# A change to a kernel

A Trainium2 kernel in raw Bass. Each change is traced through the code before it is run; then its result is given, and at the end why.

## The inputs

From the reference program:

~~~python
kernel_name = 'mk_lm_tower_d2_tok_ids512_r4_0f3d0c'
~~~

The reference program's inputs, by name, type and shape:

~~~text
x: int32 [4, 512]
L0_tok_emb_table: float32 [16, 89]
L0_tok_proj_w: float32 [528, 39]
L0_tok_proj_b: float32 [39]
L0_attn_W_q: float32 [8, 128, 64]
L0_attn_W_k: float32 [8, 128, 64]
L0_attn_W_v: float32 [8, 128, 64]
L0_attn_W_o: float32 [8, 64, 128]
L0_ffn_router_w: float32 [128, 4]
L0_ffn_router_b: float32 [4]
L0_ffn_enc_w1: float32 [4, 128, 256]
L0_ffn_enc_b1: float32 [4, 256]
L0_ffn_enc_w2: float32 [4, 256, 256]
L0_ffn_enc_b2: float32 [4, 256]
L0_ffn_enc_g: float32 [4, 256]
L0_ffn_enc_beta: float32 [4, 256]
L0_ffn_attn_in_w: float32 [4, 256, 768]
L0_ffn_attn_in_b: float32 [4, 768]
L0_ffn_attn_out_w: float32 [4, 256, 256]
L0_ffn_attn_out_b: float32 [4, 256]
L0_ffn_lstm_wi_f: float32 [4, 256, 1024]
L0_ffn_lstm_wh_f: float32 [4, 256, 1024]
L0_ffn_lstm_b_f: float32 [4, 1024]
L0_ffn_lstm_wi_b: float32 [4, 256, 1024]
L0_ffn_lstm_wh_b: float32 [4, 256, 1024]
L0_ffn_lstm_b_b: float32 [4, 1024]
L0_ffn_sig_w1: float32 [4, 512, 256]
L0_ffn_sig_b1: float32 [4, 256]
L0_ffn_sig_w2: float32 [4, 256, 256]
L0_ffn_sig_b2: float32 [4, 256]
L0_ffn_tan_w1: float32 [4, 512, 256]
L0_ffn_tan_b1: float32 [4, 256]
L0_ffn_tan_w2: float32 [4, 256, 256]
L0_ffn_tan_b2: float32 [4, 256]
L0_ffn_dec_w1: float32 [4, 256, 256]
L0_ffn_dec_b1: float32 [4, 256]
L0_ffn_dec_w2: float32 [4, 256, 128]
L0_ffn_dec_b2: float32 [4, 128]
L0_ffn_dec_g: float32 [4, 128]
L0_ffn_dec_beta: float32 [4, 128]
L1_attn_A_log: float32 [64]
L1_attn_B_mat: float32 [64, 128]
L1_attn_C_mat: float32 [128, 64]
L1_attn_D_vec: float32 [128]
L1_attn_dt_w: float32 [1, 128]
L1_attn_dt_b: float32 [1]
L1_attn_gamma: float32 [128]
L1_attn_beta: float32 [128]
L1_ffn_W1: float32 [128, 128]
L1_ffn_b1: float32 [128]
L1_ffn_W2: float32 [128, 128]
L1_ffn_b2: float32 [128]
~~~

## The kernel

This version passes the check below. Parts that the changes do not touch are left out, as marked.

~~~python
import concourse.bass as bass
from concourse import mybir
from contextlib import ExitStack
import numpy as np
F32 = mybir.dt.float32
BF16 = mybir.dt.bfloat16
F32R = mybir.dt.float32r
I32 = mybir.dt.int32
ALU = mybir.AluOpType
ACT = mybir.ActivationFunctionType
AX = mybir.AxisListType
P = 128
B, S, D = 4, 512, 128
TOK = B * S
TILES = TOK // P
# ... lines 16 to 24 left out
E, DM, NH, DH = 4, 256, 16, 16
# ... lines 26 to 29 left out
    at, out = 0, {}
# ... lines 31 to 35 left out
ATT, ATT_W = columns(("aow", KH * DM), ("wi", 2 * KH * G4))
POST, POST_W = columns(("sw1", 2 * KH * DM), ("tw1", 2 * KH * DM), ("sw2", KH * DM), ("tw2", KH * DM),
                       ("dw1", KH * DM), ("dw2", KH * D))
COLS = {n: KH * i for i, n in enumerate(("eb1", "eg", "ebeta", "qb", "kb", "aob", "sb1", "tb1", "sb2", "tb2", "db1"))}
BLOCKS = G4 // P
COLS["lb"] = KH * len(COLS)
COLS_W = COLS["lb"] + 2 * BLOCKS
# ... lines 43 to 61 left out
class Core:
    def __init__(self, nc, ctx):
        self.nc, self.ctx = nc, ctx
        self.bank = [ctx.enter_context(nc.psum_tensor(f"bank{i}", [P, 512], F32)) for i in range(8)]
        self.h = self.sb(ctx, "h", [P, TILES, D])
        self.xn = self.sb(ctx, "xn", [P, TILES, D])
        self.xT = self.sb(ctx, "xT", [P, TOK])
        self.ident = self.sb(ctx, "ident", [P, P])
        self.route = self.sb(ctx, "route", [P, TILES, E])
    def sb(self, ctx, name, shape, dt=F32):
        return ctx.enter_context(self.nc.sbuf_tensor(name, shape, dt))
    def sems(self, tag, names):
        made = [self.stage.enter_context(self.nc.semaphore(f"{tag}_{n}")) for n in names.split()]
        self.made += made
        return made
    def run(self, stage, d):
        self.made = []
        with ExitStack() as self.stage:
            stage(self, d)
            clear_signals(self.nc, self.made)
def embed(core, d):
    nc = core.nc
    half = BF // 2 * VOCAB
    with ExitStack() as ctx:
# ... lines 86 to 103 left out
        loaded, zeroed, placed, cast, hot, dft_done, squared, summed, mag_ready, enc_done, enc_ready, h_done, h_kept = \
            core.sems("em", "loaded zeroed placed cast hot dft squared summed mag enc encr h kept")
        with nc.Block() as block:
            @block.sync
            def _(sp):
# ... lines 109 to 114 left out
                sp.dma_start(table[:, 0:D_EMB], d["emb_table"]).then_inc(placed, 16)
                sp.dma_start(bias[:, D_EMB:D], d["proj_b"].unsqueeze(0)).then_inc(placed, 16)
# ... lines 117 to 140 left out
            def _(pe):
# ... lines 142 to 154 left out
                pe.wait_ge(placed, 32)
# ... lines 156 to 174 left out
def layer_norm(core, tag):
    nc = core.nc
    with ExitStack() as ctx:
# ... lines 178 to 184 left out
        with nc.Block() as block:
# ... lines 186 to 201 left out
            def _(act):
                act.wait_ge(var_done, 1)
                nc.scalar.activation(std[:], var[:], ACT.Sqrt).then_inc(std_done, 1)
                for g in range(4):
                    act.wait_ge(turned, g + 1)
                    nc.scalar.activation(core.xT[:, g * 512:(g + 1) * 512], core.bank[g][:], ACT.Copy).then_inc(kept, 1)
# ... lines 208 to 215 left out
def causal_attention(core, d):
# ... lines 217 to 223 left out
    with ExitStack() as ctx:
# ... lines 225 to 254 left out
        with nc.Block() as block:
# ... lines 256 to 265 left out
            def _(pe):
                def project(i):
# ... lines 268 to 270 left out
                    if n < 2 * PAIRS_IN:
                        side, n = divmod(n, PAIRS_IN)
                        nc.tensor.matmul(bank[i % 8][:], w[:, side, n * P:(n + 1) * P], core.xT[:, b * S:(b + 1) * S],
                                         start=True, stop=True).then_inc(projected, 1)
                    else:
                        t = b * BT + n - 2 * PAIRS_IN
                        nc.tensor.matmul(bank[i % 8][:], core.xT[:, t * P:(t + 1) * P], w[:, 2], start=True,
                                         stop=True).then_inc(projected, 1)
                def score(u):
# ... lines 280 to 283 left out
                    lo, hi = qt * P, (qt + 1) * P
                    for head in range(2):
                        rows = slice(head * ADK, (head + 1) * ADK)
                        nc.tensor.matmul(bank[SCORE_BANKS[u % 2][head]][:, 0:hi], qT[rows, n, b * S + lo:b * S + hi],
                                         kT[rows, n, b * S:b * S + hi], start=True, stop=False)
                    for part in range(2):
                        for head in range(2):
                            rows = slice(head * ADK, (head + 1) * ADK)
                            last = nc.tensor.matmul(bank[SCORE_BANKS[u % 2][head]][:, lo:hi], fold16[rows, part, 0],
                                                    fold16[rows, part, 1], start=False, stop=part == 1)
                    last.then_inc(scored, 1)
                def turn(pair, piece):
# ... lines 296 to 306 left out
                    for head in range(2):
                        for kt in range(BT):
# ... lines 309 to 311 left out
                            for qt in range(kt, BT):
                                lo = at + (qt - kt) * P
                                last = nc.tensor.transpose(bank[TURN_BANKS[piece]][:, lo:lo + P],
# ... lines 315 to 341 left out
                for step in range(ALL + 1):
# ... lines 343 to 345 left out
                    if step > 0:
                        turn(step - 1, A0)
                        turn(step - 1, B0)
                        turn(step - 1, A13)
# ... lines 350 to 352 left out
                    if step > 0:
                        turn(step - 1, B13)
                        turn(step - 1, AB2)
# ... lines 356 to 366 left out
            def _(dve):
# ... lines 368 to 415 left out
                for b in range(B):
                    dve.wait_ge(o_mm, b + 1)
                    hb = core.h[:, b * BT:(b + 1) * BT]
                    nc.vector.tensor_tensor(hb, bank[b][:].rearrange("p (t d) -> p t d", d=D), hb, ALU.add
                                            ).then_inc(o_kept, 1)
            @block.scalar
            def _(act):
                def keep_projection(i):
                    act.wait_ge(projected, i + 1)
                    scale = float(ADK) ** -0.5 if projection(i)[1] < PAIRS_IN else 1.0
                    nc.scalar.activation(projected_to(i), bank[i % 8][:], ACT.Copy, scale=scale).then_inc(kept_a, 1)
# ... lines 427 to 436 left out
                def keep_turned(pair, piece):
# ... lines 438 to 440 left out
                    nc.scalar.activation(pT[:, pair % 2, piece], bank[TURN_BANKS[piece]][:], ACT.Copy
                                         ).then_inc(turn_kept_a, 1)
                def keep_values(pair):
                    b, n = divmod(pair, PAIRS_IN)
                    act.wait_ge(valued, pair + 1)
                    nc.scalar.activation(qT[:, n, b * S:(b + 1) * S], bank[6][:], ACT.Copy).then_inc(out_kept, 1)
# ... lines 447 to 464 left out
def router(core, d):
    nc = core.nc
    with ExitStack() as ctx:
# ... lines 468 to 476 left out
        with nc.Block() as block:
# ... lines 478 to 482 left out
            def _(pe):
                pe.wait_ge(loaded, 32)
                for t in range(TILES):
                    last = nc.tensor.matmul(core.bank[0][:, t * E:(t + 1) * E], core.xT[:, t * P:(t + 1) * P], rw[:],
# ... lines 487 to 510 left out
def experts_encode(core, d):
    nc, bank = core.nc, core.bank
    with ExitStack() as ctx:
# ... lines 514 to 539 left out
        def weight(s, name, part, lo, n):
            width = {"ew1": DM, "ew2": DM, "qkv": 3 * DM}[name]
            at = ENC[name] + part * width + lo
# ... lines 543 to 549 left out
        with nc.Block() as block:
            @block.sync
            def _(sp):
                def load_expert(e):
                    half = e % 2
                    for lo, hi, signal in ((0, ENC["ew2"], ew1_in), (ENC["ew2"], ENC["qkv"], ew2_in),
                                           (ENC["qkv"], ENC_W, qkv_in)):
                        sp.dma_start(w[:, half, lo:hi], d["w_encode"][e, :, lo:hi]).then_inc(signal[half], 16)
                        if lo == 0:
                            sp.dma_start(cols[:, half], d["cols"][e]).then_inc(vectors_in[half], 16)
                            for n, name in enumerate(("eb2", "vb")):
# ... lines 561 to 589 left out
            def _(pe):
                def encode1(b):
# ... lines 592 to 595 left out
                    for m in range(KH):
                        nc.tensor.matmul(bank[m][:], weight(b, "ew1", 0, m * P, P), core.xT[:, b % B * S:(b % B + 1) * S],
# ... lines 598 to 719 left out
            def _(act):
# ... lines 721 to 730 left out
                def first_part(b, side):
# ... lines 732 to 734 left out
                    nc.scalar.activation(parts[:, b % 2, side, 0], qk[:, side], ACT.Copy).then_inc(part1[side], 1)
                def second_parts(b):
                    for side in (1, 0):
                        act.wait_ge(rested[side], b + 1)
                        nc.scalar.activation(parts[:, b % 2, side, 1], rest[:, side], ACT.Copy
# ... lines 740 to 767 left out
ZX_STEPS = 16
SLABS = E * B
PARTS = 3
PIECES, PIECE = 2 * (E // 2) * KH, 2 * G4
SHARE = 512
SHARES = PIECES * PIECE // SHARE
# ... lines 774 to 783 stand in the diff
    RING_END = RING * BT * S * 2
    with ExitStack() as ctx:
        w = core.sb(ctx, "bw", [P, ATT_W - KH * G4])
        wi = (core.zx_first[:, 0].rearrange("p g n t -> p (g n t)"), w[:, ATT["wi"]:])
        cols = core.sb(ctx, "bcols", [P, COLS_W])
# ... lines 789 to 798 left out
        on = core.xn[:, 0:BT * NH * DH // D].rearrange("p t d -> p (t d)").rearrange(
            "p (t h r) -> p t h r", t=BT, h=NH)
        oT = core.xT[:, 0:KH * S].rearrange("p (k n) -> p k n", k=KH)
        aT = core.xT[:, KH * S:2 * KH * S].rearrange("p (k n) -> p k n", k=KH)
        zs = (core.zs_first, core.zx_second[:].rearrange("p w g n t -> p (w g) n t"))
# ... lines 804 to 838 left out
        with nc.Block() as block:
            @block.sync
            def _(sp):
                def load_heads(slab, half):
                    heads = slice(half * NH // 2, (half + 1) * NH // 2)
                    for side, dst in ((0, qp), (1, kp)):
                        for n, pair in enumerate(PAIRS):
# ... lines 846 to 852 left out
                def load_in_weights(e, way):
                    lo, hi = (ATT["wi"] + (way + n) * KH * G4 for n in range(2))
                    sp.dma_start(wi[way], d["w_attend"][e, :, lo:hi]).then_inc(wi_in[way], 16)
                def load_columns(e):
                    sp.dma_start(cols[:], d["cols"][e]).then_inc(cols_in, 16)
                def store_products(slab, way):
                    sp.wait_ge(z_kept, NH * slab + BLOCKS * (way + 1))
# ... lines 860 to 874 left out
                def load_parts(lo, hi):
                    sp.dma_start(core.parts[:, lo:hi], d["wh_parts"][:, lo:hi]).then_inc(parts_in, 16)
                def load_first_products(way):
                    chunk = (0, S // ZX_STEPS - 1)[way]
                    at = chunk * ZX_STEPS * BLOCKS
                    sp.wait_ge(z_stored[way], 16 * (SLABS - 1))
                    for e in range(E):
                        blocks = min(B, SLABS - 1 - e * B)
                        sp.dma_start(core.zx_first[:, way, e * B:e * B + blocks].rearrange("p g n t -> p g (n t)"),
                                     d["zx"][way, e, 0:blocks, :, at:at + ZX_STEPS * BLOCKS].rearrange("b p n -> p b n")
                                     ).then_inc(zx_first_in, 16)
                def copy_first_products(way):
                    chunk = (0, S // ZX_STEPS - 1)[way]
                    sp.wait_ge(z_kept, NH * (SLABS - 1) + BLOCKS * (way + 1))
# ... lines 889 to 897 left out
                for slab in range(SLABS + 1):
# ... lines 899 to 922 left out
                    if 0 < slab < SLABS:
# ... lines 924 to 927 left out
                        if slab % B == 0 and slab < SLABS:
                            sp.wait_ge(z_mm, NH * (slab - 1) + BLOCKS)
# ... lines 930 to 934 left out
                sp.wait_ge(z_mm, NH * (SLABS - 1) + BLOCKS)
# ... lines 936 to 943 left out
            def _(pe):
# ... lines 945 to 1012 left out
                def product(slab, n, k):
                    way, block = divmod(n, BLOCKS)
# ... lines 1015 to 1028 left out
                for j in range(LAST_STEP):
                    slab, at = turned_in(j)
                    made, first, end = products_of(j)
# ... lines 1032 to 1045 left out
                    elif end > first:
                        for k in range(KH):
                            product(made, first, k)
# ... lines 1049 to 1066 left out
                    elif end > first + 1:
                        for k in range(KH):
                            product(made, end - 1, k)
# ... lines 1070 to 1079 left out
            def _(dve):
# ... lines 1081 to 1096 left out
                def keep_product(slab, n):
                    way, block = divmod(n, BLOCKS)
# ... lines 1099 to 1103 left out
                    nc.vector.tensor_scalar(zs[way][:, :, block],
                                            product_bank(slab, n)[:].rearrange("p (c t) -> p c t", t=ZX_STEPS),
# ... lines 1106 to 1109 left out
                for j in range(LAST_STEP + 1):
                    slab, at = turned_in(j)
                    earlier, first_before, end_before = products_of(j - 1)
                    made, first, end = products_of(j)
# ... lines 1114 to 1122 left out
                    if end > first:
                        keep_product(made, first)
# ... lines 1125 to 1136 left out
            def _(pool):
                def split(j):
# ... lines 1139 to 1170 left out
                for j in range(HEADS):
                    split(j)
# ... lines 1173 to 1177 left out
            def _(act):
                def keep_rows(j):
                    act.wait_ge(rows_mm, j + 1)
                    nc.scalar.activation(qp[KROWS:KROWS + 3, j % NH], bank[5][KROWS:KROWS + 3, :], ACT.Copy
# ... lines 1182 to 1188 left out
                def keep_values(g):
# ... lines 1190 to 1192 left out
                    nc.scalar.activation(o[:, g % 4], bank[6][:], ACT.Copy).then_inc(o_kept, 1)
                def keep_divided(slab, k):
# ... lines 1195 to 1197 left out
                    nc.scalar.activation(oT[:, k], turn_bank(slab, k)[:], ACT.Copy).then_inc(oT_kept, 1)
# ... lines 1199 to 1230 left out
CHAINS = ((0, 0), (1, 0), (0, 1), (1, 1))
# ... lines 1232 to 1236 left out
HS_STEPS = 32
TURN = 2 * HS_STEPS
def recurrence(core, d):
    nc, bank = core.nc, core.bank
    chains = len(CHAINS)
    pairs = E // 2
    with ExitStack() as ctx:
        parts = core.parts[:].rearrange("p (w g k n e q c) -> p w g k n e q c", w=2, g=pairs, k=KH, n=PARTS, e=2, q=QUARTERS)
        zx = (core.zx_first, core.zx_second)
        hs = core.sb(ctx, "lhs", [P, 2, 2, KH, E * B, HS_STEPS])
        tz = core.sb(ctx, "ltz", [P, chains, BLOCKS * SLOT])
        half = core.sb(ctx, "lhalf", [P, chains, 2, BLOCKS, ROWS_OF_8])
# ... lines 1249 to 1266 left out
            return core.sems("ls", " ".join(f"{name}{x}" for x in range(chains)))
        (made, turned, paired, summed, gated, multiplied, celled, tanhed, stated, rest1, ready, placed) = (
            four(n) for n in ("made", "turned", "paired", "summed", "gated", "multiplied", "celled", "tanhed", "stated", "rest1",
                              "ready", "placed"))
        zx_in = [core.sems("ls", "zxin00 zxin01"), core.sems("ls", "zxin10 zxin11")]
# ... lines 1272 to 1286 stand in the diff
                with pe.Fori(0, S // PE_STEPS) as turn:
                    for i in range(PE_STEPS):
                        for x, (way, g) in enumerate(CHAINS):
                            pe.wait_ge(ready[x], PE_STEPS * turn + i + 1)
# ... lines 1291 to 1299 left out
                            last.then_inc(made[x], 1)
            @block.vector
            def _(dve):
                def turn_products(x, t):
                    dve.wait_ge(made[x], t + 1)
                    nc.vector.transpose(tz[:, x].rearrange("p (n w) -> p n w", w=SLOT)[:, :, 0:32],
                                        bank[x][:, 0:256].rearrange("p (n c) -> p n c", n=BLOCKS)).then_inc(turned[x], 1)
                def sum_pairs(x, t):
                    dve.wait_ge(placed[x], t + 1)
                    dve.wait_ge(turned[x], t + 1)
                    rows = tz[:, x].rearrange("p (n m r) -> p m n r", n=BLOCKS, r=ROWS_OF_8)
# ... lines 1311 to 1365 left out
            def _(pool):
# ... lines 1367 to 1382 left out
                for way in range(2):
                    for buf in range(2):
                        pool.sem_inc(hs_out[way][buf], 1)
                def keep_state(x, i):
                    way, g = CHAINS[x]
                    at = i % HS_STEPS if way == 0 else HS_STEPS - 1 - i % HS_STEPS
                    out = hs[:, way, i // HS_STEPS % 2, :, 8 * g:8 * g + 8, at]
                    return nc.gpsimd.tensor_tensor(out.rearrange("p k (e b) -> p k e b", e=2), units(gate[:, x, 2]),
                                                   units(tc[:, x]), ALU.mult)
                def place_input(x, i):
                    way, g = CHAINS[x]
                    at = i % ZX_STEPS if way == 0 else ZX_STEPS - 1 - i % ZX_STEPS
                    rows = tz[:, x].rearrange("p (n w) -> p n w", n=BLOCKS)[:, :, 32:32 + ROWS_OF_8]
                    nc.gpsimd.tensor_copy(rows, zx[i // ZX_STEPS % 2][:, way, 8 * g:8 * g + 8, :, at].rearrange(
                        "p r n -> p n r")).then_inc(placed[x], 1)
                for t in range(S):
                    for x, (way, g) in enumerate(CHAINS):
                        if t % ZX_STEPS == 0 and g == 0 and t > 0:
                            chunk = t // ZX_STEPS
                            pool.wait_ge(zx_in[way][chunk % 2], 16 * ((chunk + 1) // 2))
                        if t % HS_STEPS == 1 and g == 0:
                            pool.wait_ge(hs_out[way][t // HS_STEPS % 2], 16 * (t // TURN) + 1)
                        pool.wait_ge(tanhed[x], t + 1)
                        keep_state(x, (t - 1) % TURN)
                        place_input(x, t)
# ... lines 1408 to 1413 stand in the diff
                    for x, (w, g) in enumerate(CHAINS):
                        if w == way:
                            sp.wait_ge(placed[x], steps)
                def store_and_load(turn, more):
                    for c in range(TURN // ZX_STEPS):
                        for way in range(2):
# ... lines 1420 to 1437 stand in the diff
    nc, bank = core.nc, core.bank
    STEPS = E * B
    Y_BANK = 2
    HALVES = B // 2
    IN, OWN, OUT = range(3)
    HIGH, LOW = range(2)
    PRODUCTS = ((HIGH, HIGH), (HIGH, LOW), (LOW, HIGH))
    SPLIT_W = POST["dw2"]
    SPLIT = 512
    BESIDE = 2
    TURN_BANKS = {IN: (4, 5, 3, 4), OUT: (7, 6, 0, 1)}
# ... lines 1449 to 1460 stand in the diff
        gt = core.sb(ctx, "cgt", [P, 4, S])
        g = core.sb(ctx, "cg", [P, KH, S])
        g_parts = core.sb(ctx, "cgparts", [P, 2, KH, S], F32R)
        d1 = core.sb(ctx, "cd1", [P, KH, S])
# ... lines 1465 to 1487 left out
        sg = core.sb(ctx, "ssg", [P, TILES, D])
        hbeta = core.sb(ctx, "shbeta", [P, TILES, D])
        h2 = core.sb(ctx, "sh2", [P, TILES, D])
        mw = core.sb(ctx, "fw", [P, 2, P])
        wm = core.sb(ctx, "fwm", [P, 2, P])
# ... lines 1493 to 1499 stand in the diff
        norm_std = core.sb(ctx, "nstd", [P, 3, TILES])
        norm_rstd = core.sb(ctx, "nrstd", [P, 3, TILES])
        shift = core.sb(ctx, "nshift", [P, TILES])
        (tail_in, masked, wide_ready, a_exp, a_ready, dtu_mm, sig_done, dt_done, da_done, dbu_done, scanned, beta_added,
         y2_mm, normed_beside, centred, h2_done, hb_done, mixed1, acted, mixed2, finished, stored) = core.sems(
            "tl", "in masked wide aexp aready dtumm sig dt da dbu scanned betaadded ymm beside centred h2 hb mix1 acted mix2 "
# ... lines 1506 to 1509 left out
        (hid_mm, hid_kept, gate_mm, gate_kept, product, d1_mm, d1_kept, y_mm,
# ... lines 1511 to 1514 left out
        (mem_in, mem_high, mem_low, sw_high, sw_low, tw_high, tw_low, rest_high, rest_low, hid_high, hid_low, g_high,
         g_low) = core.sems("ea", "memin memhigh memlow swhigh swlow twhigh twlow resthigh restlow hidhigh hidlow ghigh "
                                  "glow")
        sw_in, tw_in, rest_in = core.sems("ea", "sw tw rest")
        dw2_in, vectors_in = (core.sems("ea", f"{n}0 {n}1") for n in ("dw2", "vec"))
        def weight(name, part, k, m):
            at = POST[name] + k * DM + m * P
# ... lines 1522 to 1527 left out
        with nc.Block() as block:
            @block.sync
            def _(sp):
                def load_tail():
                    for dst, src in ((bT, d["B_T"]), (dtw, d["dt_w"]), (alog, d["A_log"]), (cT, d["C_T"]),
                                     (dtb, d["dt_b"].partition_broadcast(P)), (diag, d["D_diag"]),
                                     (gamma, d["gamma"].partition_broadcast(P)), (beta, d["beta"].partition_broadcast(P)),
                                     (mw, d["mix_w"]), (keep, d["tril_T"]), (b1, d["mix_b1"]),
# ... lines 1536 to 1549 stand in the diff
                    sp.dma_start(rows[:, e % 2], d["rows"][e, ROWS["db2"]:ROWS_W].partition_broadcast(P)
                                 ).then_inc(vectors_in[e % 2], 16)
                    sp.dma_start(dw2[:, e % 2], d["w_after"][e, :, SPLIT_W:POST_W]).then_inc(dw2_in[e % 2], 16)
                def load_first_weights(e):
                    load_weights(e, 0, POST["tw1"], sw_in, sw_low, 2)
# ... lines 1555 to 1565 stand in the diff
                load_tail()
                for s in range(2, STEPS):
                    load_states(s)
                    if s % B == 1 and 1 < s // B + 1 < E:
                        e = s // B + 1
                        sp.wait_ge(y_mm, B * (e - 1))
                        sp.wait_ge(summed, BT * B * (e - 1))
                        load_first_weights(e)
                        load_later_weights(e)
                        load_vectors(e)
                for b in range(B):
                    sp.wait_ge(finished, b + 1)
                    sp.dma_start(d["out"].rearrange("(t p) d -> p t d", p=P)[:, b * BT:(b + 1) * BT],
                                 result[:, b * BT:(b + 1) * BT]).then_inc(stored, 16)
# ... lines 1580 to 1592 stand in the diff
                    high, low = (parts[:, part, at:at + SPLIT] for part in (HIGH, LOW))
                    nc.gpsimd.tensor_copy(high, w[:, at:at + SPLIT]).then_inc(high_done, 1)
# ... lines 1595 to 1608 stand in the diff
                def split_decoder_weights(e):
                    if e > 0:
                        pool.wait_ge(d1_mm, KH * B * e)
                    split_columns(POST["dw1"], rest_high, rest_low, 3 * e + 3)
# ... lines 1613 to 1619 stand in the diff
                        split_hidden_weights(s // B)
                        split_gate_weights(s // B)
                pool.wait_ge(tail_in, TAIL_LOADS * 16)
                nc.gpsimd.tensor_copy(dtw_wide[:], dtw[:, 0:1].broadcast_to([P, NST])).then_inc(wide_ready, 1)
                nc.gpsimd.tensor_tensor(wm[:], mw[:], keep[:].unsqueeze(1).broadcast_to([P, 2, P]), ALU.mult
                                        ).then_inc(masked, 1)
                for b in range(B):
                    of = slice(b * BT, (b + 1) * BT)
                    pool.wait_ge(summed, BT * (STEPS - B + b + 1))
                    nc.gpsimd.tensor_tensor(hbeta[:, of], core.h[:, of], beta[:].unsqueeze(1).broadcast_to([P, BT, D]),
                                            ALU.add).then_inc(beta_added, 1)
                for b in range(B):
                    of = slice(b * BT, (b + 1) * BT)
                    pool.wait_ge(h2_done, BT * (b + 1))
                    nc.gpsimd.tensor_tensor(hb[:, of], h2[:, of], b2[:].unsqueeze(1).broadcast_to([P, BT, D]),
                                            ALU.add).then_inc(hb_done, 1)
            @block.tensor
            def _(pe):
                def hidden(s):
                    for m in range(4):
# ... lines 1640 to 1643 left out
                        for k in range(4):
                            if m == 0:
                                pe.wait_ge(mem_low, 4 * s + k + 1)
                            for of_w, of_x in PRODUCTS:
                                last = nc.tensor.matmul(
                                    bank[4 + m][:], weight(("sw1", "tw1")[m // 2], of_w, k, m % 2),
                                    mem_parts[:, s % 2, of_x, k], start=k == 0 and (of_w, of_x) == PRODUCTS[0],
                                    stop=k == 3 and (of_w, of_x) == PRODUCTS[-1])
                        last.then_inc(hid_mm, 1)
# ... lines 1653 to 1682 left out
                def decode2(s):
                    pe.wait_ge(gate_kept, min(4 * (s + 1) + 1, 4 * STEPS))
# ... lines 1685 to 1687 left out
                    for t in range(BT):
                        for k in range(KH):
                            last = nc.tensor.matmul(bank[Y_BANK][:, t * D:(t + 1) * D], d1[:, k, t * P:(t + 1) * P],
                                                    dw2[:, s // B % 2, k * D:(k + 1) * D], start=k == 0,
                                                    stop=k == KH - 1)
                    last.then_inc(y_mm, 1)
                for s in range(STEPS):
# ... lines 1695 to 1700 left out
                def turn(norm, b):
# ... lines 1702 to 1707 left out
                    if norm == IN:
                        if b < 2:
                            pe.wait_ge(hid_kept, 4 * STEPS)
                        elif b == 2:
                            pe.wait_ge(gate_kept, 4 * STEPS)
# ... lines 1713 to 1726 left out
                def steps_and_inputs(b):
                    half = slice(b % 2 * NST, (b % 2 + 1) * NST)
                    x = core.xT[:, b * S:(b + 1) * S]
                    pe.wait_ge(n_kept[IN], b + 1)
                    if b == 0:
                        pe.wait_ge(hid_kept, 4 * STEPS)
                        pe.wait_ge(wide_ready, 1)
                        pe.wait_ge(tail_in, TAIL_LOADS * 16)
                    elif b == 2:
                        pe.wait_ge(d1_kept, KH * STEPS)
                    nc.tensor.matmul(bank[DT_BANKS[b // 2]][half, :], dtw_wide[:], x, start=True, stop=True)
                    nc.tensor.matmul(bank[U_BANKS[b // 2]][half, :], bT[:], x, start=True, stop=True).then_inc(dtu_mm, 1)
                def feed_through(b):
                    if b == 0:
                        pe.wait_ge(n_kept[IN], 2)
                    elif b == 1:
                        pe.wait_ge(y_kept, STEPS)
                    else:
                        pe.wait_ge(n_kept[IN], b + 1)
                    for t in range(BT):
                        at = b * S + t * P
                        nc.tensor.matmul(bank[STATE_BANKS[b]][:, t * D:(t + 1) * D], core.xT[:, at:at + P], diag[:],
# ... lines 1749 to 1756 left out
                def mix1(b):
# ... lines 1758 to 1760 left out
                    nc.tensor.matmul(bank[STATE_BANKS[b]][:], wm[:, 0], core.xT[:, b * S:(b + 1) * S], start=True,
                                     stop=True).then_inc(mixed1, 1)
                def mix2(b):
                    pe.wait_ge(acted, b + 1)
                    for t in range(BT):
                        last = nc.tensor.matmul(bank[TURN_BANKS[OUT][b]][:, t * D:(t + 1) * D],
                                                act_out[:, b, t * P:(t + 1) * P], wm[:, 1], start=True, stop=True)
                    last.then_inc(mixed2, 1)
                decode1(STEPS - 1)
                turn(IN, 0)
                pe.wait_ge(y_kept, STEPS - 1)
                decode2(STEPS - 1)
                turn(IN, 1)
                steps_and_inputs(0)
                turn(IN, 2)
# ... lines 1776 to 1779 left out
                turn(IN, 3)
# ... lines 1781 to 1786 left out
                for half in range(2):
                    for b in (2 * half, 2 * half + 1):
                        turn(OUT, b)
# ... lines 1790 to 1793 left out
            def _(act):
# ... lines 1795 to 1805 left out
                def keep_turned(norm, b):
                    act.wait_ge(n_turned[norm], b + 1)
                    nc.scalar.activation(core.xT[:, b * S:(b + 1) * S], bank[TURN_BANKS[norm][b]][:], ACT.Copy
# ... lines 1809 to 1818 left out
                    act.wait_ge(n_shift[OUT], b + 1 if b < BESIDE else b)
                    for t in range(b * BT, (b + 1) * BT):
                        nc.scalar.activation(core.xn[:, t], h2[:, t], ACT.Identity, scale=norm_rstd[:, OUT, t:t + 1],
                                             bias=shift[:, t:t + 1]).then_inc(n_normed[OUT], 1)
                def bend(b):
# ... lines 1824 to 1836 stand in the diff
                        nc.scalar.activation(hid_parts[:, HIGH, m], bank[4 + m][:], ACT.Relu, bias=bias
                                             ).then_inc(hid_high, 1)
# ... lines 1839 to 1844 stand in the diff
                        act.wait_ge(gate_mm, 4 * s + m + 1)
                        nc.scalar.activation(gt[:, m], bank[(m + 2) % 4][:], (ACT.Sigmoid, ACT.Tanh)[m // 2],
                                             bias=col(s, ("sb2", "tb2")[m // 2], m % 2)).then_inc(gate_kept, 1)
                    if s == 2:
# ... lines 1849 to 1852 left out
                    if s >= STEPS - 2:
                        root_of(IN, s - STEPS + 2)
                decode1(STEPS - 1)
                keep_turned(IN, 0)
                root_of(IN, 2)
                root(STEPS - 1)
# ... lines 1859 to 1886 left out
            def _(dve):
# ... lines 1888 to 1928 left out
                def measure(norm, b):
# ... lines 1930 to 1933 left out
                    else:
                        dve.wait_ge(summed, BT * (STEPS - B + b + 1))
# ... lines 1936 to 1969 left out
                def centre(b):
                    for t in range(BT):
                        nc.vector.scalar_tensor_tensor(
                            out=sg[:, b * BT + t], in0=bank[STATE_BANKS[b]][:, t * D:(t + 1) * D],
                            scalar=norm_mv[:, OWN, b * BT + t, 0:1], in1=gamma[:], op0=ALU.subtract, op1=ALU.mult
                            ).then_inc(centred, 1)
                def add_to_h(b):
# ... lines 1977 to 1979 left out
                    for t in range(b * BT, (b + 1) * BT):
                        nc.vector.scalar_tensor_tensor(out=h2[:, t], in0=sg[:, t], scalar=norm_rstd[:, OWN, t:t + 1],
                                                       in1=hbeta[:, t], op0=ALU.mult, op1=ALU.add).then_inc(h2_done, 1)
# ... lines 1983 to 1988 left out
                def finish(b):
                    of = slice(b * BT, (b + 1) * BT)
                    dve.wait_ge(mixed2, b + 1)
                    dve.wait_ge(hb_done, b + 1)
# ... lines 1993 to 2001 stand in the diff
                        nc.vector.tensor_copy(high, w[:, at:at + SPLIT]).then_inc(sw_high, 1)
                        dve.wait_ge(sw_high, 2 * e + n + 1)
                        nc.vector.tensor_tensor(low, w[:, at:at + SPLIT], high, ALU.subtract).then_inc(sw_low, 1)
                def rest_of_hidden(s, m):
                    dve.wait_ge(hid_high, 4 * s + m + 1)
                    dve.wait_ge(hid_kept, 4 * s + m + 1)
                    nc.vector.tensor_tensor(hid_parts[:, LOW, m], hid[:, m], hid_parts[:, HIGH, m], ALU.subtract
                                            ).then_inc(hid_low, 1)
                def gate(s, m):
# ... lines 2011 to 2013 left out
                    nc.vector.tensor_copy(g_parts[:, HIGH, m], g[:, m]).then_inc(g_high, 1)
                    dve.wait_ge(g_high, KH * s + m + 1)
                    nc.vector.tensor_tensor(g_parts[:, LOW, m], g[:, m], g_parts[:, HIGH, m], ALU.subtract
                                            ).then_inc(g_low, 1)
                split_first_weights(0)
                for k in range(4):
                    dve.wait_ge(mem_high, k + 1)
                    nc.vector.tensor_tensor(mem_parts[:, 0, LOW, k], memT[:, k], mem_parts[:, 0, HIGH, k], ALU.subtract
                                            ).then_inc(mem_low, 1)
# ... lines 2023 to 2025 left out
                for s in range(STEPS):
                    for m in range(4):
                        rest_of_hidden(s, m)
                    if s % B == B - 1 and s < STEPS - 1:
# ... lines 2030 to 2039 left out
                    if s > STEPS - B:
                        measure(IN, s - STEPS + B - 1)
                    if s >= STEPS - 2:
                        normalise(s - STEPS + 2)
                keep_decoded(STEPS - 1)
                normalise(2)
                norm_and_sum(STEPS - 1)
# ... lines 2047 to 2073 left out
def pack(x, **w):
# ... lines 2075 to 2118 left out
    out["w_after"] = n.concatenate([rows(spread(ff[c])) for c in ("sig_w1", "tan_w1")]
                                   + [rows(ff[c]) for c in ("sig_w2", "tan_w2", "dec_w1", "dec_w2")], 2)
    inb = ff["attn_in_b"]
    out["cols"] = n.concatenate(
        [cols(a) for a in (ff["enc_b1"], ff["enc_g"], ff["enc_beta"], inb[:, 0:DM], inb[:, DM:2 * DM],
                           ff["attn_out_b"], ff["sig_b1"], ff["tan_b1"], ff["sig_b2"], ff["tan_b2"], ff["dec_b1"])]
        + [n.moveaxis(permute_gates(ff["lstm_b_" + c]).reshape(E, BLOCKS, P), 1, 2) for c in "fb"], 2)
# ... lines 2126 to 2128 left out
    wh = wh.reshape(2, E // 2, 2, KH, P, BLOCKS, 4, 32)
# ... lines 2130 to 2143 left out
def build(nc, d):
    with ExitStack() as ctx:
        core = Core(nc, ctx)
        d["zx"] = nc.dram_tensor("zx", (2, E, B, P, S * BLOCKS), F32, kind="Internal").ap()
# ... lines 2148 to 2150 left out
        d["hs"] = nc.dram_tensor("hs", (2, KH, E, B, P, S), F32, kind="Internal").ap()
# ... lines 2152 to 2176 left out
~~~

## The check

Each version is built for the chip and then run in the instruction-level simulator with its race detector on. The run must end, and the outputs must be finite and agree with the reference within bounds. A version can fail by a data race, a semaphore race, a deadlock, NaN or inf, wrong values, a read of memory that it has not written, or a refusal by the build. The simulator fills memory that was never written with NaN and refuses most reads of bytes that still belong to an earlier tile.

## Change 1, to the kernel above

~~~diff
--- before.py
+++ after.py
@@ -774,10 +774,10 @@
 SHARES_IN = 3
 def experts_attend(core, d):
     nc, bank = core.nc, core.bank
+    core.zs_first = core.sb(core.ctx, "lzsfirst", [P, S // ZX_STEPS, BLOCKS, ZX_STEPS])
     core.lstm = core.ctx.enter_context(ExitStack())
     core.parts = core.sb(core.lstm, "lparts", [P, PIECES * PARTS * PIECE], BF16)
     core.zx_first = core.sb(core.lstm, "lzxfirst", [P, 2, SLABS, BLOCKS, ZX_STEPS])
-    core.zs_first = core.sb(core.lstm, "lzsfirst", [P, S // ZX_STEPS, BLOCKS, ZX_STEPS])
     core.zx_second = core.sb(core.lstm, "lzxsecond", [P, 2, SLABS, BLOCKS, ZX_STEPS])
     core.z_last = core.lstm.enter_context(nc.semaphore("ls_zlast"))
     parts_in, zx_first_in = core.sems("ba", "partsin zxfirst")
@@ -1272,15 +1272,25 @@
         hs_out = [core.sems("ls", "hsout00 hsout01"), core.sems("ls", "hsout10 hsout11")]
         (zeroed,) = core.sems("ls", "zeroed")
         core.made.append(core.z_last)
+        core.w_first, core.mem_first, core.hs_last = (
+            core.ctx.enter_context(nc.semaphore(f"ls_{n}")) for n in ("wfirst", "memfirst", "hslast"))
+        mem = core.xT[:].rearrange("p (k s) -> p k s", k=4)
+        LAST_CHUNK = S // HS_STEPS - 1
         def load_zx(sp, way, c, buf):
             first = c * ZX_STEPS if way == 0 else c * -ZX_STEPS + (S - ZX_STEPS)
             sp.dma_start(zx[buf][:, way].rearrange("p g n t -> p g (n t)"),
                          d["zx"][way].rearrange("e b p n -> p (e b) n")[:, :, bass.ds(first * BLOCKS, ZX_STEPS * BLOCKS)]
                          ).then_inc(zx_in[way][buf], 16)
-        def store_hs(sp, way, c, buf):
+        def store_hs(sp, way, c, buf, signal):
             first = c * HS_STEPS if way == 0 else c * -HS_STEPS + (S - HS_STEPS)
             sp.dma_start(d["hs"][way].rearrange("k e b p t -> p (k e b) t")[:, :, bass.ds(first, HS_STEPS)],
-                         hs[:, way, buf].rearrange("p k g t -> p (k g) t")).then_inc(hs_out[way][buf], 16)
+                         hs[:, way, buf].rearrange("p k g t -> p (k g) t")).then_inc(signal, 16)
+        def load_first_states(sp, way):
+            lo = (0, HS_STEPS)[way]
+            sp.wait_ge(hs_out[way][0], 16 * (S // TURN) + 1)
+            sp.dma_start(mem[:, 2 * way:2 * way + 2, lo:lo + S - HS_STEPS],
+                         d["hs"][way, :, 0, 0, :, lo:lo + S - HS_STEPS].rearrange("k p t -> p k t")
+                         ).then_inc(core.mem_first, 16)
         with nc.Block() as block:
             @block.tensor
             def _(pe):
@@ -1408,6 +1418,12 @@
                 for x in range(chains):
                     pool.wait_ge(tanhed[x], S + 1)
                     keep_state(x, TURN - 1).then_inc(placed[x], 1)
+                for x, (way, g) in enumerate(CHAINS):
+                    if g == 0:
+                        at = (S - HS_STEPS, 0)[way]
+                        pool.wait_ge(placed[x], S + 1)
+                        nc.gpsimd.tensor_copy(mem[:, 2 * way:2 * way + 2, at:at + HS_STEPS],
+                                              hs[:, way, LAST_CHUNK % 2, :, 0]).then_inc(core.mem_first, 1)
             @block.sync
             def _(sp):
                 def both(way, steps):
@@ -1420,18 +1436,24 @@
                             if more or c < 2:
                                 both(way, TURN * turn + ZX_STEPS * (c + 1))
                                 load_zx(sp, way, TURN // ZX_STEPS * turn + (c + 2), c % 2)
+                            if not more and c == 2:
+                                load_first_states(sp, way)
                             if c % 2 == 1:
                                 both(way, TURN * turn + ZX_STEPS * (c + 1) + 1)
-                                store_hs(sp, way, 2 * turn + c // 2, c // 2)
+                                store_hs(sp, way, 2 * turn + c // 2, c // 2,
+                                         hs_out[way][c // 2] if more or c == 1 else core.hs_last)
                 sp.wait_ge(core.z_last, 2 * 16)
                 for way in range(2):
                     load_zx(sp, way, 1, 1)
+                sp.dma_start(core.zs_first[:].rearrange("p c n t -> p (c n t)")[:, 0:POST["dw2"]],
+                             d["w_after"][0, :, 0:POST["dw2"]]).then_inc(core.w_first, 16)
                 with sp.Fori(0, S // TURN - 1) as turn:
                     store_and_load(turn, True)
                 store_and_load(S // TURN - 1, False)
                 for way in range(2):
-                    for buf in range(2):
-                        sp.wait_ge(hs_out[way][buf], 16 * (S // TURN) + 1)
+                    sp.wait_ge(hs_out[way][1], 16 * (S // TURN - 1) + 1)
+                sp.wait_ge(core.mem_first, 2 * 16)
+                sp.wait_ge(core.w_first, 16)
     core.lstm.close()
 TAIL_LOADS = 12
 def experts_after(core, d):
@@ -1449,12 +1471,12 @@
     DT_BANKS, U_BANKS = (6, 0), (7, 1)
     STATE_BANKS = (5, 2, 3, 4)
     with ExitStack() as ctx:
-        w = core.sb(ctx, "cw", [P, SPLIT_W])
+        w = core.zs_first[:].rearrange("p c n t -> p (c n t)")
         parts = core.sb(ctx, "cwparts", [P, 2, SPLIT_W], F32R)
         dw2 = core.sb(ctx, "cdw2", [P, 2, POST_W - SPLIT_W])
         cols = core.sb(ctx, "ccols", [P, 2, COLS_W])
         rows = core.sb(ctx, "crows", [P, 2, 3 * D])
-        memT = core.sb(ctx, "cmemT", [P, 4, S])
+        memT = core.xT[:].rearrange("p (k s) -> p k s", k=4)
         mem_parts = core.sb(ctx, "cmemparts", [P, 2, 2, 4, S], F32R)
         hid = core.sb(ctx, "chid", [P, 4, S])
         hid_parts = core.sb(ctx, "chidparts", [P, 2, 4, S], F32R)
@@ -1493,7 +1515,9 @@
         keep = core.sb(ctx, "fkeep", [P, P])
         b1 = core.sb(ctx, "fb1", [P, 1])
         b2 = core.sb(ctx, "fb2", [P, D])
-        act_out, hb, result = memT, hbeta, sg
+        act_out = core.sb(ctx, "fact", [P, B, S])
+        hb, result = hbeta, sg
+        core.made += [core.w_first, core.mem_first, core.hs_last]
         norm_stats = core.sb(ctx, "nstats", [P, 3, TILES, 6])
         norm_mv = core.sb(ctx, "nmv", [P, 3, TILES, 2])
         norm_var = core.sb(ctx, "nvar", [P, 3, TILES])
@@ -1536,14 +1560,12 @@
                                      (b2, d["mix_b2"].partition_broadcast(P))):
                         sp.dma_start(dst[:], src).then_inc(tail_in, 16)
                 def load_states(s):
-                    if s > 0:
-                        sp.wait_ge(mem_low, 4 * s)
+                    sp.wait_ge(mem_low, 4 * s)
                     for way in range(2):
                         sp.dma_start(memT[:, 2 * way:2 * way + 2],
                                      d["hs"][way, :, s // B, s % B].rearrange("k p t -> p k t")).then_inc(mem_in, 16)
                 def load_weights(e, lo, hi, signal, split, per_expert):
-                    if e > 0:
-                        sp.wait_ge(split, per_expert * e)
+                    sp.wait_ge(split, per_expert * e)
                     sp.dma_start(w[:, lo:hi], d["w_after"][e, :, lo:hi]).then_inc(signal, 16)
                 def load_vectors(e):
                     sp.dma_start(cols[:, e % 2], d["cols"][e]).then_inc(vectors_in[e % 2], 16)
@@ -1555,11 +1577,9 @@
                 def load_later_weights(e):
                     load_weights(e, POST["tw1"], POST["sw2"], tw_in, tw_low, 2)
                     load_weights(e, POST["sw2"], SPLIT_W, rest_in, rest_low, 3)
-                load_first_weights(0)
-                load_states(0)
-                load_later_weights(0)
                 load_vectors(0)
                 load_vectors(1)
+                sp.wait_ge(core.hs_last, 2 * 16)
                 load_states(1)
                 load_first_weights(1)
                 load_later_weights(1)
@@ -1580,13 +1600,9 @@
                 sp.wait_ge(stored, 16 * B)
             @block.gpsimd
             def _(pool):
-                def split_states(s):
-                    pool.wait_ge(mem_in, 32 * (s + 1))
-                    if s >= 2:
-                        pool.wait_ge(hid_mm, 4 * (s - 1))
+                def rest_of_states(s):
                     for k in range(4):
                         high, low = (mem_parts[:, s % 2, part, k] for part in (HIGH, LOW))
-                        nc.gpsimd.tensor_copy(high, memT[:, k]).then_inc(mem_high, 1)
                         pool.wait_ge(mem_high, 4 * s + k + 1)
                         nc.gpsimd.tensor_tensor(low, memT[:, k], high, ALU.subtract).then_inc(mem_low, 1)
                 def split_columns(at, high_done, low_done, n):
@@ -1595,14 +1611,16 @@
                     pool.wait_ge(high_done, n)
                     nc.gpsimd.tensor_tensor(low, w[:, at:at + SPLIT], high, ALU.subtract).then_inc(low_done, 1)
                 def split_hidden_weights(e):
-                    pool.wait_ge(tw_in, 16 * (e + 1))
                     if e > 0:
+                        pool.wait_ge(tw_in, 16 * e)
                         pool.wait_ge(hid_mm, 4 * B * e)
+                    else:
+                        pool.wait_ge(core.w_first, 16)
                     for n in range(2):
                         split_columns(POST["tw1"] + n * SPLIT, tw_high, tw_low, 2 * e + n + 1)
                 def split_gate_weights(e):
-                    pool.wait_ge(rest_in, 16 * (e + 1))
                     if e > 0:
+                        pool.wait_ge(rest_in, 16 * e)
                         pool.wait_ge(gate_mm, 4 * B * e)
                     for n in range(2):
                         split_columns(POST[("sw2", "tw2")[n]], rest_high, rest_low, 3 * e + n + 1)
@@ -1613,7 +1631,7 @@
                 split_hidden_weights(0)
                 split_gate_weights(0)
                 for s in range(1, STEPS):
-                    split_states(s)
+                    rest_of_states(s)
                     if s % B == 1:
                         split_decoder_weights(s // B)
                     elif s % B == 0:
@@ -1824,13 +1842,14 @@
                     act.wait_ge(mixed1, b + 1)
                     nc.scalar.activation(act_out[:, b], bank[STATE_BANKS[b]][:], ACT.Gelu, bias=b1[:, 0:1]
                                          ).then_inc(acted, 1)
+                def high_of_states(s, k):
+                    nc.scalar.activation(mem_parts[:, s % 2, HIGH, k], memT[:, k], ACT.Copy).then_inc(mem_high, 1)
+                act.wait_ge(core.mem_first, 2 * 16 + 2)
+                for k in range(4):
+                    high_of_states(0, k)
                 for s in range(STEPS):
                     if s % B == 0:
                         act.wait_ge(vectors_in[s // B % 2], 32 * (s // B // 2 + 1))
-                    if s == 0:
-                        for k in range(4):
-                            act.wait_ge(mem_in, 32)
-                            nc.scalar.activation(mem_parts[:, 0, HIGH, k], memT[:, k], ACT.Copy).then_inc(mem_high, 1)
                     for m in range(4):
                         bias = col(s, ("sb1", "tb1")[m // 2], m % 2)
                         act.wait_ge(hid_mm, 4 * s + m + 1)
@@ -1839,6 +1858,9 @@
                         if s > 0:
                             act.wait_ge(hid_low, 4 * (s - 1) + m + 1)
                         nc.scalar.activation(hid[:, m], bank[4 + m][:], ACT.Relu, bias=bias).then_inc(hid_kept, 1)
+                        if s < STEPS - 1:
+                            act.wait_ge(mem_in, 32 * (s + 1))
+                            high_of_states(s + 1, m)
                     if s > 0:
                         decode1(s - 1)
                     for m in range(4):
@@ -1993,9 +2015,11 @@
                     nc.vector.tensor_tensor(result[:, of], bank[TURN_BANKS[OUT][b]][:].rearrange("p (t n) -> p t n", t=BT),
                                             hb[:, of], ALU.add).then_inc(finished, 1)
                 def split_first_weights(e):
-                    dve.wait_ge(sw_in, 16 * (e + 1))
                     if e > 0:
+                        dve.wait_ge(sw_in, 16 * e)
                         dve.wait_ge(hid_mm, 4 * B * e - 2)
+                    else:
+                        dve.wait_ge(core.w_first, 16)
                     for n in range(2):
                         at = POST["sw1"] + n * SPLIT
                         high, low = (parts[:, part, at:at + SPLIT] for part in (HIGH, LOW))
~~~

### Trace

1. The diff in order.
 - `zs_first` moves from `core.lstm` to `core.ctx`, ahead of the lstm tensors.
 - Recurrence adds semaphores `w_first`, `mem_first` and `hs_last`, a view `mem` of `core.xT`, a `signal` argument on `store_hs`, and `load_first_states`.
 - Pool's tail copies the last `hs` chunk into `mem`.
 - SP stores chunk 15 on `hs_last`, loads expert 0's weights into `zs_first`, and has new closing waits.
 - `experts_after`: `w` becomes `zs_first`, `memT` becomes `xT`, `act_out` gets its own tensor.
 - The first loads and their waits go; the high halves move from Pool to ACT; `sw_in`, `tw_in`, `rest_in` and `mem_in` counts drop by one load.

2. Shapes. `G4` is 1024 and `BLOCKS` 8, so `zs_first` holds 32*8*16 = 4096 floats. `POST["dw2"]` is 1024+1024+512+512+512 = 3584, so the weights fit. `mem` is 2048 floats as 4x512. `hs[:, way, 1, :, 0]` is [P, 2, 32], matching 32 columns of `mem`; slab 0 belongs to g = 0. `tensor_copy` on Pool touches SBUF only. Space in `experts_after` changes by +16384 - 14336 - 8192 + 8192 = +2048 bytes. Lines 1465 to 1487 are left out, so no total can be formed.

3. Is `zs_first` free when `w_first` is issued? `sp.wait_ge(core.z_last, 2 * 16)` precedes it, and the same wait already guarded `load_zx(sp, way, 1, 1)` into the other `zs` buffer. The stores behind `z_last` are in left-out lines. Nothing printed contradicts this.

4. Coverage of state 0. Way 0 loads columns 0 to 479 by DMA and 480 to 511 by Pool. Way 1 loads 32 to 511 by DMA and 0 to 31 by Pool, since its chunk 15 starts at 512-32-480 = 0. Every byte of `mem` is written. Pool waits `placed[x] >= 513`, the increment of the last `keep_state`.

5. Are the DRAM bytes read by `load_first_states` complete? The DMA reads time chunks 0 to 14 of `d["hs"]`. It is issued in turn 7 at c == 2. Its only wait is `sp.wait_ge(hs_out[way][0], 16 * (S // TURN) + 1)`, that is 129, covering the eight even chunks 0, 2, ..., 14. The odd chunks 1, ..., 13 signal `hs_out[way][1]`.

6. Who has waited for odd chunk 13? It is stored in turn 6 at c == 3, bringing `hs_out[way][1]` to 16*7+1 = 113. Pool waits for 113 at t = 481 (t % 32 == 1, t // 32 = 15, t // 64 = 7). SP's last progress before the load is `both(way, 448+32+1)`, placed >= 481, reached by `place_input(x, 480)`, which precedes Pool's wait at t = 481. At c == 2 with `more` false there is no further `both`. SP's own wait for 113 stands at the end, after the load. Chunk 11 and earlier are covered by Pool's wait at t = 417 (97). Only chunk 13 stays open, columns 416 to 447 on way 0 and 64 to 95 on way 1.

7. Could the shared SP queue close it? The DMA text of the Trainium skill says completion is not FIFO per issuing engine, and that a DMA reading what an earlier one wrote must wait on that one's completion semaphore. It also says a semaphore write lands after earlier writes from the same SDMA engine; chunk 14's store has chunk 13's shape, so on silicon its full count would very likely cover chunk 13. That is an engine-level property, not a wait on chunk 13's own semaphore. A detector ordering by semaphores has no edge from chunk 13's store to this read. The values would very probably be right, as the store is 32 steps old.

8. `mem_first` receives 2*16 from DMA and 2 from Pool. ACT waits 34, the full total. SP's closing `sp.wait_ge(core.mem_first, 2 * 16)` can be met by 30 DMA counts plus 2 from Pool, since Pool's copies and the DMAs are not ordered. That is a wait which different increments can meet. Data stays safe through ACT's 34, but the wait itself is ambiguous.

9. Chunk 15's stores signal `hs_last`, first awaited in `experts_after`, while `hs` is freed earlier. By bump order `hs` sits near bytes 172800 to 189184: 25344 core, 16384, 98304, 16384, 16384 below it. In `experts_after` printed buffers up to `d1` end near 157744, and those hold everything that the printed lines write before the `hs_last` wait (`parts`, `dw2`, `cols`, `rows`, `mem_parts`, `hid`, `hid_parts`). Decode and later work follows ACT's `mem_in` wait, which follows `hs_last`. No overlap appears in printed lines.

10. The moved high halves. ACT writes `mem_parts[(s+1)%2]` after `hid_mm >= 4*s+m+1`, so `hidden(s-1)` has finished reading that half; this replaces Pool's removed `hid_mm` wait. Loading s+1 waits `mem_low >= 4*(s+1)`, and each low half follows its high half.

11. Deadlock? At s = 0, ACT needs `mem_in` 32 from `load_states(1)`, which needs `mem_low` 4 from DVE. At s = 1, state 2 follows `rest_low >= 3`, which Pool gives after `rest_of_states(1)`, fed by ACT's step 0. At s = 5, state 6 needs y_mm 4 (decode2(3) waits gate_kept 17, from ACT step 4), summed 16 and rest_low 6 (d1_mm 8). Printed lines show no dependence on ACT step 5; PE's exact order is left out.

12. `xT` reuse at the tail: `keep_turned(IN, 0)` comes after ACT waited for all `hid_mm` of step 15, which needs every `mem_low`. `act_out` no longer aliases anything.

13. Ranking. The unordered DRAM read of chunk 13 is met first, in turn 7, on every schedule that tracks semaphores only. The ambiguous `mem_first` wait comes at the end of the same stage. The forecast is a data race on `d["hs"]`; doubt remains over whether same-queue stores count as ordered.

Verdict before the run: it fails with a data race (chance of passing: 27 in 100).

### Result

The version failed with a semaphore race.

~~~text
SemaphoreRace: SP (I-76997) waits for semaphore $127 ls_memfirst >= 32, which can be met by SP (I-76985) (incremented it to 16), SP (I-76987) (incremented it to 32) and also by SP (I-76985) (incremented it to 16), SP (I-76987) (incremented it to 32), Pool (I-76802) (incremented it to 33), Pool (I-76804) (incremented it to 34): on hardware the wait may pass after either.
~~~

## Trying a fix

Step 8 found it: SP's closing wait for 32 on `ls_memfirst` admits DMA increments I-76985 and I-76987 or Pool's I-76802 and I-76804. It must count all 34. Steps 5 to 7's open read of chunk 13 gets a wait for 113 on `hs_out[way][1]`.

~~~diff
--- before.py
+++ after.py
@@ -1289,4 +1289,5 @@
             lo = (0, HS_STEPS)[way]
             sp.wait_ge(hs_out[way][0], 16 * (S // TURN) + 1)
+            sp.wait_ge(hs_out[way][1], 16 * (S // TURN - 1) + 1)
             sp.dma_start(mem[:, 2 * way:2 * way + 2, lo:lo + S - HS_STEPS],
                          d["hs"][way, :, 0, 0, :, lo:lo + S - HS_STEPS].rearrange("k p t -> p k t")
@@ -1453,5 +1454,5 @@
                 for way in range(2):
                     sp.wait_ge(hs_out[way][1], 16 * (S // TURN - 1) + 1)
-                sp.wait_ge(core.mem_first, 2 * 16)
+                sp.wait_ge(core.mem_first, 2 * 16 + 2)
                 sp.wait_ge(core.w_first, 16)
     core.lstm.close()
~~~

A wait for 34 needs both DMAs and both Pool copies, so no other set of increments meets it. Pool's tail needs nothing that SP issues after it, so no deadlock follows. The count 113 is the whole of `hs_out[way][1]`: one from Pool and seven stores, all issued before turn 7. What remains is a fault hidden behind the first, likely in the reuse of `hs` by the next stage or in the space total. Chance of passing: 77 in 100.

The patched version passed the check.

The run confirms the wait for 34: the patch cures the semaphore race and keeps the change, though it was not run on a chip. "Or Pool's I-76802 or I-76804" misreads: they add 2, so DMA counts are needed too. "Open read of chunk 13" is false: the full 129 covers it, so that added wait is spare order. A separate semaphore for Pool's copies would also do. The `hs` reuse and the space total were guesses, and the pass bears out neither as a fault.

## Why change 1 failed

The rule, from the message, is that a wait must not be meetable by different increments that nothing orders. Before the change state 0 was loaded by DMAs alone on `mem_in`, and ACT waited for their whole count, so no compute engine's increment could stand in for a DMA's.

On a chip the early pass looks harmless in the printed code, not run. The Trainium skill's DMA text says a count climbs as engines finish, so 30 + 2 can really occur. Yet ACT, the first printed reader of `memT`, waits for all 34. Later readers follow `mem_high`, and `load_states(1)` waits for `mem_low`. What lies between the stages is left out.

The trace in hindsight. Step 8 worked out this fault exactly: "30 DMA counts plus 2 from Pool". Step 13 then ranked it second, behind the read of chunk 13.

Steps 5 and 6 found no wait on chunk 13's own semaphore ahead of the read, which is correct. Step 6 then called chunk 13 open, as if only such a wait could order it, and that is false. Step 7 itself cited the closing fact: the semaphore increment lands only after every earlier write from that SDMA engine. `store_hs` gives chunks 13 and 14 the same shape, issued in turn from SP, so they use the same engines. The full count of 129 for chunk 14 therefore covers chunk 13. "Engine-level property" was no ground to call it a fault.

Step 13's forecast that this read would be met first, as a data race, was not borne out: the run reported only the closing wait. The patched version adds a wait before that read, so its pass does not show how the check judges the read without one. The space sum of step 2 recounts correctly.

To carry over. When increments of one semaphore come from sources that are not ordered with each other, such as DMAs and a compute engine, check every wait on it whose threshold is below the full total, even where a later reader waits for all of it. Such a wait is sound if each increment that it does not count is ordered after the wait or after the increments that it counts. Before calling a DMA read unordered, check whether a full count on a later, same-shaped DMA from the same queue already covers the earlier write.
